# A change to a kernel

A Trainium2 kernel in raw Bass. Each change is traced through the code before it is run; then its result is given, and at the end why.

## The inputs

The reference program's inputs, by name, type and shape:

~~~text
x: float32 [16, 128, 256]
ctx_1024: float32 [16, 128, 256]
mask_Bx1xS2_ik1: int32 [16, 1, 128]
L0_ffn_in_proj_w: float32 [4, 768, 256]
L0_ffn_in_proj_b: float32 [4, 768]
L0_ffn_out_proj_w: float32 [4, 256, 256]
L0_ffn_out_proj_b: float32 [4, 256]
L0_ffn_ln1_w: float32 [4, 256]
L0_ffn_ln1_b: float32 [4, 256]
L0_ffn_lin1_w: float32 [4, 1024, 256]
L0_ffn_lin1_b: float32 [4, 1024]
L0_ffn_lin2_w: float32 [4, 256, 1024]
L0_ffn_lin2_b: float32 [4, 256]
L0_ffn_ln2_w: float32 [4, 256]
L0_ffn_ln2_b: float32 [4, 256]
L0_ffn_gate_w: float32 [4, 256]
L0_ffn_gate_b: float32 [4]
L1_xattn_Wq: float32 [256, 256]
L1_xattn_bq: float32 [256]
L1_xattn_Wk: float32 [256, 256]
L1_xattn_bk: float32 [256]
L1_xattn_Wv: float32 [256, 256]
L1_xattn_bv: float32 [256]
L1_xattn_Wo: float32 [256, 256]
L1_xattn_bo: float32 [256]
L1_ffn_index_b: int32 [512]
L1_ffn_index_t: int32 [512]
L1_ffn_sw1: float32 [128, 256]
L1_ffn_sb1: float32 [128]
L1_ffn_sw2: float32 [128, 256]
L1_ffn_sb2: float32 [128]
L1_ffn_sw3: float32 [256, 128]
L1_ffn_sb3: float32 [256]
L1_ffn_s_ln_g: float32 [128]
L1_ffn_s_ln_b: float32 [128]
L1_ffn_sg_w: float32 [1, 256]
L1_ffn_sg_b: float32 [1]
L1_ffn_eg_w: float32 [8, 256]
L1_ffn_eg_b: float32 [8]
L1_ffn_exp_bias: float32 [8]
L1_ffn_ew1: float32 [8, 128, 256]
L1_ffn_eb1: float32 [8, 128]
L1_ffn_ew2: float32 [8, 128, 256]
L1_ffn_eb2: float32 [8, 128]
L1_ffn_ew3: float32 [8, 256, 128]
L1_ffn_eb3: float32 [8, 256]
L1_ffn_sel_ln_g: float32 [128]
L1_ffn_sel_ln_b: float32 [128]
~~~

## The kernel

This version passes the check below. Parts that the changes do not touch are left out, as marked.

~~~python
import concourse.bass as bass
from concourse import mybir
from contextlib import ExitStack
B, S, D = 16, 128, 256
KC = D // 128
H, HD = 16, 16
E, TOPK = 4, 2
DFF = 1024
FC = DFF // 128
EM, HM, M = 8, 128, 512
MT = M // 128
UNITS = B * TOPK
# ... lines 13 to 20 left out
W_EXP = W_L2 + FC * D
W_ALL = E * W_EXP
QCH = W_ALL // (2 * B)
LOW = QCH // 2
LOWC = 256
OWN = 1
W_CAUS = KC * 4 * D
T_E12, T_E3 = 0, KC * EM * 2 * HM
T_ALL = T_E3 + EM * D
TCHUNKS = 12
# ... lines 31 to 34 left out
VC_V, VC_O, VC_SG, VC_SB, VC_ALL = 0, 256, 512, 640, 768
U_EG, U_EB, U_GB, U_XB = 0, 128, 256, 265
U_ALL = U_XB + EM
R_STAGE, R_TVEC, R_COMB = 512, 512 + 2 * TCH, V_EXP + 512
# ... lines 39 to 41 left out
C_ID, C_ME, C_MO, C_RNK4, C_ID4, C_RNK8, C_M, C_HALF, C_EPS, C_POW = 0, 128, 129, 130, 134, 138, 146, 150, 151, 152
C_NEG = C_POW + WORD
C_ALL = C_NEG + 1
K_SEL, K_CS, K_CT, K_ROW = 0, 512, 640, 768
NROW = E + 1
K_ALL = K_ROW + NROW
# ... lines 48 to 55 left out
def norm_of(u):
    k = prep_of(u)
    return None if k is None else (k, k % B)
stats_of = norm_of
def attends(n):
    return not isinstance(n, int) or n >= 0
def causal(n):
    return isinstance(n, int) and n >= UNITS
def encodes(u):
    return not isinstance(u, int) or 0 <= u < UNITS
# ... lines 66 to 72 stand in the diff
    AX = mybir.AxisListType
    ds = bass.ds
    stack = ExitStack()
    with stack:
        def sb(name, shape, dt=f32):
            return stack.enter_context(nc.sbuf_tensor(name, shape, dt))
        ps = stack.enter_context(nc.psum_tensor("ps", [128, 8, 512], f32))
        x = sb("x", [128, B * D])
        w_hi = sb("w_hi", [128, W_ALL], bf16)
        w_lo = sb("w_lo", [128, W_ALL], bf16)
        vec = sb("vec", [128, V_ALL])
        b1hl = sb("b1hl", [128, B_ALL], bf16)
        cst = sb("cst", [128, C_ALL])
        identb = sb("identb", [128, 128], bf16)
        kst = sb("kst", [128, K_ALL], bf16)
# ... lines 88 to 106 left out
        pT = sb("pT", [128, H, 128])
# ... lines 108 to 123 left out
        t2 = sb("t2", [128, D])
        t2s = (h[:, 256:512], t2[:, :])
        y2 = sb("y2", [128, D])
        st = sb("st", [128, 4, 6])
        mv = sb("mv", [128, 6, 2])
        rs = sb("rs", [128, 6, 1])
        junk = sb("junk", [128, 3])
# ... lines 131 to 144 left out
        vc = stage[:, :, :].rearrange("p a w -> p (a w)")[:, W_CAUS:W_CAUS + VC_ALL]
        tstage = vec[:, R_STAGE:R_STAGE + 2 * TCH].rearrange("p (a w) -> p a w", a=2)
        tvec = vec[:, R_TVEC:R_TVEC + U_ALL]
        acc, fin = x1b, x1
        v2 = (v, qk[:, :].rearrange("p (h k) -> p h k", k=32))
        x1b2 = (h[:, 0:D], x1b[:, :])
        sde = h[:, 768:768 + 2 * HM]
        s12_b, s3_b = vec[:, 0:2 * D].bitcast(bf16), vec[:, V_EXP:V_EXP + D].bitcast(bf16)
        s12_hi, s12_lo = s12_b[:, 0:KC * 2 * HM], s12_b[:, KC * 2 * HM:2 * KC * 2 * HM]
        s3_hi, s3_lo = s3_b[:, 0:D], s3_b[:, D:2 * D]
# ... lines 155 to 163 stand in the diff
            return stack.enter_context(nc.semaphore(name))
        (x_in0, x_in1, x_in2, ctx_in00, ctx_in01, ctx_in10, ctx_in11, ctx_in20, ctx_in21, cst_in, kst_in, mask_in, maskt_in,
         w_in0, w_in1, w_in2, w_in3, vec_in, b1_in, gw_in, wc_in, vc_in, tvec_in) = (sem(n) for n in (
             "x_in0", "x_in1", "x_in2", "ctx_in00", "ctx_in01", "ctx_in10", "ctx_in11", "ctx_in20", "ctx_in21", "cst_in",
             "kst_in", "mask_in", "maskt_in", "w_in0", "w_in1", "w_in2", "w_in3", "vec_in", "b1_in", "gw_in", "wc_in", "vc_in", "tvec_in"))
# ... lines 169 to 180 left out
        g_prod, g_log, g_fill, g_dve, g_exp, g_words, g_ready = (
# ... lines 182 to 189 left out
        (res1, l1_stats, l1_var, l1_veps, l1_rstd, l1_xn, l1_g, x1_ready, x1b_ready) = (
            sem(n) for n in ("res1", "l1_stats", "l1_var", "l1_veps", "l1_rstd", "l1_xn", "l1_g", "x1_ready",
                             "x1b_ready"))
# ... lines 193 to 197 left out
        c_ctx, sw_in, sw_hi, sw_ready, sv_in, tw_in0, tw_in1, tw_hi, tw_lo, s_comb, s_shared, s_out = (
            sem("c_" + n) for n in ("ctx", "sw_in", "sw_hi", "sw_ready", "sv_in", "tw_in0", "tw_in1", "tw_hi", "tw_lo",
# ... lines 200 to 204 left out
        tg_in, tb_in, idx_in, row_in, tg_hi, tg_split, d_gidx, d_sidx, d_idx, d_gather, d_gshared, d_chain, d_fin, d_out = (
            sem("d_" + n) for n in ("tg_in", "tb_in", "idx_in", "row_in", "tg_hi", "tg_split", "gidx", "sidx", "idx", "gather", "gshared",
                                    "chain", "fin", "out"))
        d_xT, d_xhi, d_xsplit, d_gl, d_gb, d_ge, d_sel, d_diff, d_we, d_oT, d_oTs = (
            x1T_psum, x1T_hi, x1T_split, h_a, h_b, hh_a, hh_b, hl_a, hl_b, ff_psum, res2)
# ... lines 210 to 215 stand in the diff
        tg_l = sb("tg_l", [128, KC, EM + 1], bf16)
        tb = v[0:EM, :, :].rearrange("p h k -> p (h k)")
        ids = sb("ids", [128, 10, MT])
        gidx = sb("gidx", [128, MT], i32)
        sidx = sb("sidx", [128, MT], i32)
# ... lines 221 to 227 stand in the diff
        free += MT * EM * 128
        xm = w_hi[:, free:free + 2 * EM * 2 * KC * 128].rearrange("p (a e c k) -> p a e c k", a=2, e=EM, k=128)
        free += 2 * EM * 2 * KC * 128
        zm = w_hi[:, free:free + 2 * EM * 2 * 128].rearrange("p (a e c k) -> p a e c k", a=2, e=EM, k=128)
        xT = w_lo[:, T_ALL:T_ALL + MT * 2 * KC * 128].rearrange("p (t c k) -> p t c k", t=MT, k=128)
        zT = w_lo[:, T_ALL + 2048:T_ALL + 2560].rearrange("p (a c k) -> p a c k", a=2, k=128)
        ident = cst[:, C_ID:C_ID + 128]
# ... lines 235 to 252 left out
        block = stack.enter_context(nc.Block())
        @block.sync
        def _(sp):
            sp.dma_start(x[:, 0:2 * D], x_d[:, 0:2 * D]).then_inc(x_in0, 16)
            sp.dma_start(cst[:, :], cst_d).then_inc(cst_in, 16)
# ... lines 258 to 266 left out
            sp.dma_start(kraw, kst_d).then_inc(kst_in, 16)
            sp.dma_start(x[:, 4 * D:], x_d[:, 4 * D:]).then_inc(x_in2, 16)
            sp.dma_start(idx_i[:, 0, :], ib_d).then_inc(idx_in, 16)
            sp.dma_start(idx_i[:, 1, :], it_d).then_inc(idx_in, 16)
            for c0, width, rows_f in b1f:
                sp.dma_start(rows_f, b1_d[:, c0:c0 + width]).then_inc(b1_in, 16)
            sp.dma_start(s12_raw, sw_d[:, 0:KC * 2 * HM]).then_inc(sw_in, 16)
            sp.dma_start(s3_raw, sw_d[:, KC * 2 * HM:]).then_inc(sw_in, 16)
            sp.dma_start(s12_bias, sv_d[:, 0:D].broadcast_to([128, D])).then_inc(sv_in, 16)
            sp.dma_start(s3_bias, sv_d[:, D:2 * D].broadcast_to([128, D])).then_inc(sv_in, 16)
            sp.wait_ge(cst_ready, 1)
            def bias_rows(e):
                sp.dma_start(vec[:, ds(e * V_EXP + 2 * D, V_EXP - 2 * D)],
                             vec_d[:, ds(e * V_EXP + 2 * D, V_EXP - 2 * D)].broadcast_to([128, V_EXP - 2 * D])).then_inc(vec_in, 16)
# ... lines 281 to 305 left out
            sp.dma_start(vc, vc_d.broadcast_to([128, VC_ALL])).then_inc(vc_in, 16)
            sp.wait_ge(a_x, B)
            sp.dma_start(ctxc[:, :], ctx_d[:, 0:D]).then_inc(c_ctx, 16)
            def next_weights(c, j):
                sp.wait_ge(tw_lo, c - 1)
# ... lines 311 to 314 left out
            def put_tokens(b):
                sp.wait_ge(s_y, b + A1)
                sp.dma_start(comb_d[ds(b * S, S), 0:D], x[:, ds(b * D, D)]).then_inc(s_comb, 16)
                sp.dma_start(comb_d[ds(b * S, S), D:2 * D], t1[:, :]).then_inc(s_comb, 16)
            def put_shared(b):
                sp.wait_ge(s_sum, b + A1)
                sp.dma_start(shared_d[ds(b * S, S), :], acc[:, :]).then_inc(s_shared, 16)
                sp.dma_start(out[ds(b * S, S), :], fin[:, :]).then_inc(s_out, 16)
# ... lines 323 to 329 left out
            sp.dma_start(tstage[:, 0, :], tw_d[:, 0:TCH]).then_inc(tw_in0, 16)
            sp.dma_start(tstage[:, 1, :], tw_d[:, TCH:2 * TCH]).then_inc(tw_in1, 16)
            sp.dma_start(tvec, tvec_d.broadcast_to([128, U_ALL])).then_inc(tvec_in, 16)
# ... lines 333 to 340 stand in the diff
                    put_tokens(i * 2 + (j - 1) if j else (i - 1) * 2 + 1)
                    put_shared((i - 2) * 2 + j)
                    next_context(i * 2 + (j + 3))
                    next_weights((i - 1) * 2 + j, j)
# ... lines 345 to 357 stand in the diff
            sp.wait_ge(d_out, 16 * MT)
        def word_of(engine, g):
            return engine.value_load(words[0:1, ds(g, 1)], min_val=0, max_val=4 ** WORD - 1)
# ... lines 361 to 363 left out
        def _(pe):
            mm = nc.tensor.matmul
# ... lines 366 to 600 left out
            def sh_z(b):
                pe.wait_ge(s_z, b + A1)
                transposed(lambda c: h[:, 512:512 + HM], 6, 256, 1).then_inc(s_zT, 1)
            def sh_out(b, follows):
                pe.wait_ge(s_zsplit, b + A1)
                pe.wait_ge(s_hb, follows + A1)
                split_products(ps[:, 7, 0:D], lambda c: hh[:, 0, :], lambda c: hl[:, 0, :],
                               lambda c: s3_hi, lambda c: s3_lo, 1).then_inc(s_o, 1)
            def block(n, slot, ex, kp, next_k=None, fetch=None):
                m, f, g = n + 1, n - 1, n - 2
                causal_n, causal_m = causal(n), causal(m)
                if not isinstance(m, int) or m > 2:
                    pe.wait_ge(hl_b, m - 2)
                projection_v(None if causal_m else ex(1)[0])
                if encodes(g):
                    second(g, 1, ex(-2)[0])
                if attends(n):
                    values(n, slot, 0)
                    values(n, slot, 1)
                if encodes(f):
                    pe.wait_ge(v_sb, m + 1)
                    x1_transposes(f)
                if encodes(g):
                    second(g, 0, ex(-2)[0])
                if fetch is not None:
                    fetch()
                if attends(n):
                    o_rows(n)
                scores(m, causal_m)
                if kp is not None:
                    pe.wait_ge(qk_split, m + 1)
                    prep(kp, isinstance(kp, int) and kp >= B)
                if encodes(f):
                    hidden(f, 1, *ex(-1))
                if attends(n):
                    o_transposes(n)
                if encodes(f):
                    hidden(f, 0, *ex(-1))
                shift_transpose(m)
                if attends(n):
                    out_proj(n, None if causal_n else ex(0)[0])
                if next_k is not None:
                    pe.wait_ge(qk_split, m + 1)
                    base, e = (None, E) if causal(n + 2) else ex(2)
                    projection_qk(next_k, base, e)
                scores_T(m, causal_m)
            def block_c(b, slot, ex=None):
# ... lines 648 to 692 left out
            pe.wait_ge(g_words, 1)
# ... lines 694 to 703 left out
            for n in range(-1, UNITS + 1):
                if n == UNITS - 2:
                    pe.wait_ge(wc_ready, 1)
# ... lines 707 to 739 stand in the diff
            def chosen_products(dst, bias, t, masked, chunks, w0, stride):
                mm(dst, ohT[:, 128 * t:128 * t + 128], bias, start=True, stop=False)
                for e in range(EM):
                    for c in range(chunks):
                        w = slice(w0 + c * stride + D * e, w0 + c * stride + D * e + D)
                        mm(dst, masked[:, e, c, :], w_hi[:, w], start=False, stop=False)
                        mm(dst, masked[:, e, chunks + c, :], w_hi[:, w], start=False, stop=False)
                        last = mm(dst, masked[:, e, c, :], w_lo[:, w], start=False, stop=(e == EM - 1 and c == chunks - 1))
# ... lines 748 to 753 stand in the diff
                pe.wait_ge(d_z, D1 + t)
# ... lines 755 to 768 stand in the diff
            A = nc.scalar.activation
            def copy(dst, src):
                return nc.scalar.copy(dst, src)
            act.dma_start(mask_i, mask_d.broadcast_to([PIECES, B * S])).then_inc(mask_in, 16)
# ... lines 773 to 776 left out
            act.dma_start(gate_b[:, :], gb_d.broadcast_to([128, E])).then_inc(gw_in, 16)
            act.wait_ge(cst_in, 16)
            copy(identb[:, :], ident)
            def both_evict(i):
                for j in range(2):
                    act.wait_ge(a_T, i * 2 + (j + 1))
                    copy(yca[j], ps[:, 4 * j, :]).then_inc(a_hi, 1)
            def weights_high(i, q):
                act.wait_ge(w_in[q], i * 16 + 16)
                copy(w_hi[:, ds(i * (4 * QCH) + q * QCH, QCH)], stage[:, q, :]).then_inc(w_hi_ready, 1)
# ... lines 787 to 791 left out
            def mask_diagonals(i):
                if i == 0:
                    act.wait_ge(mask_ready, 16)
                for j in range(2):
                    b = i * 2 + j
                    A(diag[j], ident, ACT.Copy, scale=m01[:, b:b + 1]).then_inc(a_split, 1)
            def probs_evict(i):
                act.wait_ge(a_pT, i * 2 + 2)
                copy(h[:, 512:768], ps[:, 2 + 4 * (i % 2), 0:256]).then_inc(a_pTs, 2)
# ... lines 801 to 803 left out
            for i in range(PAIRS):
# ... lines 805 to 814 left out
                if i == 0:
                    act.wait_ge(kst_in, 16)
                    copy(kst[:, :], kraw).then_inc(cst_ready, 1)
# ... lines 818 to 824 left out
            copy(ycT_hi[:, 0:KC, :], ps[:, 4, 0:D].rearrange("p (c k) -> p c k", k=128)).then_inc(yT_hi, 1)
# ... lines 826 to 828 left out
            copy(wc_hi, wc_raw).then_inc(wc_hi_ready, 1)
# ... lines 830 to 856 left out
            def oo(u):
                act.wait_ge(oo_psum, u + 1)
                copy(ooh[:, :, :], ps[:, 5, 0:D].rearrange("p (c k) -> p c k", k=128)).then_inc(oo_hi, 1)
            def x1_hi(u):
                act.wait_ge(x1T_psum, u + 1)
                copy(xh[:, :, :], ps[:, 6, 0:D].rearrange("p (c k) -> p c k", k=128)).then_inc(x1T_hi, 1)
# ... lines 863 to 866 left out
            def block(n, kp):
                m, f = n + 1, n - 1
                if attends(n):
                    exps(n)
                qk_hi(m)
                if attends(n):
                    o_evict(n)
                if encodes(f):
                    x1_hi(f)
                if kp is not None:
                    prep(kp, 2 * KC if isinstance(kp, int) and kp >= B else KC)
                if encodes(f):
                    relu(f, 1)
                if attends(n):
                    oo(n)
                shift(m)
                if encodes(f):
                    relu(f, 0)
            def tw(c, turn, j):
                act.wait_ge(tw_in1 if j else tw_in0, turn * 16)
                copy(w_hi[:, ds(c * TCH, TCH)], tstage[:, j, :]).then_inc(tw_hi, 1)
            def sh_y(b):
                act.wait_ge(s_yT, b + A1)
                copy(xh[:, :, :], ps[:, 6, 0:D].rearrange("p (c k) -> p c k", k=128)).then_inc(s_yhi, 1)
            def sh_e(b):
# ... lines 892 to 894 left out
                A(sde[:, 0:HM], h[:, 0:HM], ACT.Tanh, scale=0.5).then_inc(s_e, 1)
            def sh_zhi(b):
                act.wait_ge(s_zT, b + A1)
                copy(hh[:, 0, :], ps[:, 6, 256:256 + HM]).then_inc(s_zhi, 1)
            def block_c(b, weights=None):
                n, m = b + UNITS, b + (UNITS + 1)
                if served(b):
                    exps(n)
                if served(b + 1):
                    qk_hi(m)
                if served(b):
                    o_evict(n)
                if served(b - 1):
                    sh_y(b - 1)
                if weights is not None:
                    tw(*weights)
                if served(b):
                    oo(n)
                if served(b + 1):
                    shift(m)
                if served(b - 3):
                    sh_zhi(b - 3)
                if served(b + 2):
                    prep(b + (B + 2), 2 * KC)
                if served(b - 1):
# ... lines 920 to 926 stand in the diff
            copy(tg_h[:, :, :], tg[:, :, :]).then_inc(tg_hi, 1)
            for i in range(2):
                act.wait_ge(d_xT, D1 + i)
                copy(xT[:, 2 * i:2 * i + 2, 0:KC, :],
# ... lines 931 to 936 stand in the diff
            act.wait_ge(d_diff, D1)
# ... lines 938 to 946 stand in the diff
                act.wait_ge(d_zT, D1 + t)
                copy(zT[:, t % 2, 0, :], ps[:, 4 + t % 2, 0:HM]).then_inc(d_zhi, 1)
            for step, t in ((choice, 0), (choice, 1), (choice, 2), (hidden_exp, 0), (choice, 3), (hidden_exp, 1),
                            (z_hi, 0), (hidden_exp, 2), (z_hi, 1), (hidden_exp, 3), (z_hi, 2), (z_hi, 3)):
                step(t)
        @block.vector
        def _(dve):
            tt, ts, stt, cp = (nc.vector.tensor_tensor, nc.vector.tensor_scalar, nc.vector.scalar_tensor_tensor,
                               nc.vector.tensor_copy)
            def stats(src, i, n, done_stats, done_var):
                nc.vector.memset(junk[:, 0:1], 0.0)
                nc.vector.bn_stats(st[:, i, :], src).then_inc(done_stats, 1)
                dve.wait_ge(done_stats, n + 1)
                nc.vector.memset(junk[:, 1:2], 0.0)
                nc.vector.bn_aggr(mv[:, i, :], st[:, i, :]).then_inc(done_var, 1)
            def normalized(dst, src, i):
                return ts(dst, src, mv[:, i, 0:1], rs[:, i, :], ALU.subtract, ALU.mult)
            nc.vector.memset(ones[:, :], 1.0).then_inc(ones_ready, 1)
            nc.vector.memset(junk[:, 0:1], 0.0).then_inc(s_shared, 16)
            nc.vector.memset(junk[:, 1:2], 0.0).then_inc(s_out, 16)
            nc.vector.memset(dsm[:, 7, 0:1], 0.0).then_inc(a_g, 16)
            dve.wait_ge(s_shared, 16)
# ... lines 969 to 976 left out
            def pair_tokens(i):
                for j in range(2):
# ... lines 979 to 981 left out
                    normalized(ya[j][:, :], tokens_of(i)[j], j).then_inc(a_q, 1)
            def masked_keys(c0, c1):
                ts(neg[:, c0:c1], mask_i[:, c0:c1], 0.0, cst[0:PIECES, C_NEG:C_NEG + 1], ALU.is_equal, ALU.mult).then_inc(neg_ready, 8)
            def pair_maxima(i):
# ... lines 986 to 989 left out
                ts(mx[:, 2:4], mx[:, 0:2], -SCALE_A, None, ALU.mult).then_inc(a_bias, 2)
            def pair_sums(i):
# ... lines 992 to 994 left out
                ts(mx[:, 8:10], mx[:, 6:8], KEEP, None, ALU.mult).then_inc(a_keep, 2)
            def pair_x(i):
# ... lines 997 to 1000 left out
                for j in range(2):
                    stt(xb[j], ps[:, 3 + 4 * (i % 2), D * j:D * j + D], mx[:, 8 + j:9 + j], xb[j], ALU.mult, ALU.add).then_inc(a_x, 1)
            def gate_stats(i):
                slot = 2 + 2 * (i % 2)
                for j in range(2):
                    dve.wait_ge(a_x, i * 2 + (j + 1))
                    nc.vector.memset(junk[:, 0:1], 0.0)
                    nc.vector.bn_stats(st[:, 2 + j, :], tokens_of(i)[j]).then_inc(a_gstats, 1)
# ... lines 1009 to 1019 left out
            def weights_quarter(i):
                dve.wait_ge(w_hi_ready, i * 4 + OWN + 1)
                c0 = i * (4 * QCH) + OWN * QCH
# ... lines 1023 to 1126 left out
            def y_of(xb, k, used):
                dve.wait_ge(y_rstd, k + 1)
                if used is not None:
                    dve.wait_ge(yT_psum, k)
                    dve.wait_ge(ybo_ready, used)
                normalized(y[:, :], xb, 0).then_inc(y_ready, 1)
# ... lines 1133 to 1159 left out
            def o_norm(u):
                dve.wait_ge(o_row, u + 1)
                rows = ps[:, 5, :].rearrange("p (h k) -> p h k", k=32)
# ... lines 1163 to 1206 left out
            words_dve = []
            def bias_of(u):
                return vec[:, ds(digit(words_dve[u // WORD], u % WORD) * V_EXP + (V_QKV + 2 * D), D)]
            def at(b):
                return x[:, ds(b * D, D)]
# ... lines 1212 to 1215 left out
            def block(n, slot, bias_m, add_b, ks, kp):
# ... lines 1217 to 1282 left out
            def sh_gnorm(b):
                dve.wait_ge(s_grs, b + A1)
                if not isinstance(b, int) or b > 0:
                    dve.wait_ge(s_gg, b + (A1 - 1))
                normalized(h[:, 640:640 + HM], h[:, 3 * HM:4 * HM], 3).then_inc(s_gn, 1)
            def sh_zlow(b):
                dve.wait_ge(s_zhi, b + A1)
                tt(hl[:, 0, :], ps[:, 6, 256:256 + HM], hh[:, 0, :], ALU.subtract).then_inc(s_zsplit, 1)
            def sh_sum(b):
                dve.wait_ge(s_o, b + A1)
                dve.wait_ge(s_shared, b * 16 + 16)
                tt(acc[:, :], ps[:, 7, 0:D], s3_bias, ALU.add).then_inc(s_sh, 1)
            def block_c(b, slot):
# ... lines 1296 to 1338 left out
                    sh_bias(b - 1)
                if served(b + 2):
                    y_low(b + (B + 2), 2 * KC)
# ... lines 1342 to 1358 stand in the diff
                ins.then_inc(d_idx, 1)
                dve.wait_ge(d_idx, links[0])
            def rows_of(src_b, src_t, fb, ft, tmp, flat, key):
                for src, f, size in ((src_b, fb, B), (src_t, ft, S)):
                    i_link(cp(f, src))
                    i_link(ts(tmp, f, 0.0, float(size), ALU.is_lt, ALU.mult))
                    i_link(tt(f, f, tmp, ALU.add))
                i_link(ts(tmp, fb, 0.0, None, ALU.is_lt))
                i_link(ts(flat, fb, float(B - 1), None, ALU.is_gt))
                i_link(tt(tmp, tmp, flat, ALU.add))
                i_link(ts(flat, ft, 0.0, None, ALU.is_lt))
                i_link(tt(tmp, tmp, flat, ALU.add))
                i_link(ts(flat, ft, float(S - 1), None, ALU.is_gt))
                i_link(tt(tmp, tmp, flat, ALU.add))
                i_link(ts(key, tmp, float(4 * B * S), None, ALU.mult))
                i_link(ts(fb, fb, 0.0, float(B - 1), ALU.max, ALU.min))
                i_link(ts(ft, ft, 0.0, float(S - 1), ALU.max, ALU.min))
# ... lines 1376 to 1387 stand in the diff
            for i in range(2):
# ... lines 1389 to 1394 stand in the diff
                ins.then_inc(d_chain, 1)
                dve.wait_ge(d_chain, step[0])
            def per_token(k):
                return dsm[:, k, :].rearrange("p (t o) -> p t o", o=1).broadcast_to([128, MT, EM])
            def const_t(c0, n, src):
                return src[:, c0:c0 + n].rearrange("p (o e) -> p o e", o=1).broadcast_to([128, MT, n])
            dve.wait_ge(d_gl, D1)
            tt(dg[:, 0, :, :], ps[:, 3, 0:16 * MT].rearrange("p (t k) -> p t k", k=16)[:, :, 0:EM + 1],
               const_t(U_GB, EM + 1, tvec), ALU.add).then_inc(d_gb, 1)
            dve.wait_ge(d_ge, D1)
            link(ts(dg[:, 2, :, :], dg[:, 1, :, :], 1.0, None, ALU.add))
            link(nc.vector.reciprocal(dg[:, 3, :, :], dg[:, 2, :, :]))
            link(tt(dg[:, 4, :, 0:EM], dg[:, 3, :, 1:EM + 1], const_t(U_XB, EM, tvec), ALU.add))
            link(nc.vector.tensor_reduce(dsm[:, 0, :], dg[:, 4, :, 0:EM], AX.X, ALU.max))
            link(tt(dg[:, 5, :, 0:EM], dg[:, 4, :, 0:EM], per_token(0), ALU.is_equal))
            link(tt(dg[:, 6, :, 0:EM], dg[:, 5, :, 0:EM], const_t(C_RNK8, EM, cst), ALU.mult))
# ... lines 1411 to 1416 stand in the diff
            dve.wait_ge(d_we, D1)
            link(ts(dsm[:, 5, :], dsm[:, 4, :], 1.0, None, ALU.add))
            link(nc.vector.reciprocal(dsm[:, 4, :], dsm[:, 5, :]))
            link(ts(dsm[:, 5, :], dsm[:, 4, :], -1.0, 1.0, ALU.mult, ALU.add))
            def mask_tokens(t):
                dve.wait_ge(d_ohb, D1 + t)
                if t >= 2:
                    dve.wait_ge(d_h, D1 + t - 2)
                oh = ohb[:, t, :, :].rearrange("p e (o k) -> p e o k", o=1)
                tt(xm[:, t % 2], xT[:, t, :, :].rearrange("p (o c) k -> p o c k", o=1).broadcast_to([128, EM, 2 * KC, 128]),
                   oh.broadcast_to([128, EM, 2 * KC, 128]), ALU.mult).then_inc(d_xm, 1)
# ... lines 1428 to 1440 stand in the diff
                dve.wait_ge(d_zsplit, D1 + t)
                oh = ohb[:, t, :, :].rearrange("p e (o k) -> p e o k", o=1)
# ... lines 1443 to 1449 stand in the diff
                         comb[:, t * 3 * D:t * 3 * D + D], ALU.mult, ALU.add))
# ... lines 1451 to 1475 stand in the diff
            tt = nc.gpsimd.tensor_tensor
            def rstd(i, n, var, veps, done):
                pool.wait_ge(var, n)
                tt(rs[:, i, :], mv[:, i, 1:2], cst[:, C_EPS:C_EPS + 1], ALU.add).then_inc(veps, 1)
                pool.wait_ge(veps, n)
                tt(rs[:, i, :], rs[:, i, :], halves, ALU.pow).then_inc(done, 1)
# ... lines 1482 to 1484 left out
            def pair_roots(i):
                pool.wait_ge(a_var, i * 2 + 2)
                tt(rs[:, 0:2, :], mv[:, 0:2, 1:2], both(cst[:, C_EPS:C_EPS + 1]), ALU.add).then_inc(a_veps, 2)
# ... lines 1488 to 1525 left out
            def at(b):
                return x[:, ds(b * D, D)]
# ... lines 1528 to 1548 left out
            def affine2(u, base):
                pool.wait_ge(l2_xn, u + 1)
                tt(y2[:, :], y2[:, :], vec[:, ds(base + V_G2, D)], ALU.mult).then_inc(l2_g, 1)
                pool.wait_ge(l2_g, u + 1)
                tt(y2[:, :], y2[:, :], vec[:, ds(base + V_B2, D)], ALU.add).then_inc(y2_ready, 1)
            def block(n, slot, ex, kp, km):
                m, f = n + 1, n - 1
                if encodes(f):
                    rstd(1, n, l1_var, l1_veps, l1_rstd)
                if kp is not None:
                    y_root(kp)
                if causal(m):
                    x_bias(m - UNITS, 1 - slot)
                else:
                    y_bias(m, km, 1 - slot, ex(1))
                if encodes(f):
                    affine1(f, ex(-1))
                    x1_bias(f, 1 - slot, ex(-1))
                if encodes(n - 3):
                    rstd(2, n - 2, l2_var, l2_veps, l2_rstd)
                    affine2(n - 3, ex(-3))
            def tw(c, j):
                pool.wait_ge(tw_hi, c + 1)
                tt(w_lo[:, ds(c * TCH, TCH)], tstage[:, j, :], w_hi[:, ds(c * TCH, TCH)], ALU.subtract).then_inc(tw_lo, 1)
            def sh_affine(b):
# ... lines 1574 to 1576 left out
                tt(h[:, 512:512 + HM], h[:, 640:640 + HM], vc[:, VC_SG:VC_SG + HM], ALU.mult).then_inc(s_gg, 1)
                pool.wait_ge(s_gg, b + A1)
                tt(h[:, 512:512 + HM], h[:, 512:512 + HM], vc[:, VC_SB:VC_SB + HM], ALU.add).then_inc(s_z, 1)
            def sh_sum(b):
                pool.wait_ge(s_sh, b + A1)
                pool.wait_ge(s_out, b * 16 + 16)
                tt(fin[:, :], acc[:, :], at(b), ALU.add).then_inc(s_sum, 1)
            def block_c(b, slot, ex=None, weights=None, between=None):
                n = b + UNITS
                if served(b - 1):
                    rstd(1, b + (A1 - 1), s_var, s_veps, s_rstd)
                if between is not None:
                    between()
                if ex is not None:
                    rstd(2, n - 2, l2_var, l2_veps, l2_rstd)
                    affine2(n - 3, ex)
                if served(b - 3):
                    rstd(3, b + (A1 - 3), s_gvar, s_gveps, s_grs)
                    sh_affine(b - 3)
                if served(b + 3):
                    y_root(b + (B + 3))
                if served(b + 1):
                    x_bias(b + 1, 1 - slot)
                if served(b - 4):
                    sh_sum(b - 4)
                if weights is not None:
                    tw(*weights)
            pool.wait_ge(vec_in, 16 * E)
            pool.wait_ge(vc_in, 16)
            pool.wait_ge(g_words, 1)
            words_pool = [word_of(pool, 0)]
            def base_of(u):
                return digit(words_pool[u // WORD], u % WORD) * V_EXP
            for n in range(-1, UNITS + 1):
                block(n, n % 2, lambda j: base_of(n + j), prep_of(n + 2), batch_of(n + 1))
# ... lines 1612 to 1619 stand in the diff
                                                 ).then_inc(done, 16)
            def gather_tokens():
                pool.wait_ge(s_comb, 16 * 2 * B)
                pool.wait_ge(d_gidx, 1)
# ... lines 1624 to 1632 stand in the diff
                pool.wait_ge(d_gn, t + D1)
# ... lines 1634 to 1642 stand in the diff
                pool.wait_ge(d_fin, t + 1)
                nc.gpsimd.indirect_dma_start(out=out[:, :],
                                             out_offset=bass.IndirectOffsetOnAxis(ap=sidx[:, t:t + 1], axis=0),
                                             in_=finD[:, t * D:(t + 1) * D], in_offset=None,
                                             bounds_check=B * S - 1, oob_is_err=False).then_inc(d_out, 16)
# ... lines 1648 to 1671 left out
    return c, k, np.arange(M, dtype=np.float32)[None, :]
# ... lines 1673 to 1675 left out
def kernel(**inputs):
# ... lines 1677 to 1681 left out
    at = {k[9:]: v for k, v in a.items() if k.startswith("L1_xattn_")}
    f1 = {k[7:]: v for k, v in a.items() if k.startswith("L1_ffn_")}
# ... lines 1684 to 1690 left out
    vc = cat([at["bv"], at["bo"], f1["s_ln_g"], f1["s_ln_b"]])[None, :]
# ... lines 1692 to 1698 left out
    tvec = cat([f1["sel_ln_g"], f1["sel_ln_b"],
                f1["sg_b"], f1["eg_b"], f1["exp_bias"]])[None, :]
    tg = cat([f1["sg_w"], f1["eg_w"]]).T.reshape(KC, 128, EM + 1).transpose(1, 0, 2)
    tb = cat([f1["eb1"], f1["eb2"], f1["eb3"]], axis=1)
    cst, kst, pos = _consts(np)
    arrays = {
        "x": tokens(a["x"]), "ctx": tokens(a["ctx_1024"]), "mask": a["mask_Bx1xS2_ik1"].reshape(1, B * S),
        "maskt": a["mask_Bx1xS2_ik1"].reshape(B, S).T,
        "w": w, "wc": wc, "vec": vec, "vc": vc, "b1": b1,
# ... lines 1708 to 1714 stand in the diff
    args = [nc.dram_tensor(k, v.shape, mybir.dt.from_np(v.dtype), kind="ExternalInput").ap() for k, v in arrays.items()]
    out = nc.dram_tensor("out", (B * S, D), mybir.dt.float32, kind="ExternalOutput").ap()
    comb = nc.dram_tensor("comb", (B * S, 2 * D), mybir.dt.float32, kind="Internal").ap()
    shared = nc.dram_tensor("shared", (B * S, D), mybir.dt.float32, kind="Internal").ap()
# ... lines 1719 to 1721 left out
~~~

## The check

Each version is built for the chip and then run in the instruction-level simulator with its race detector on. The run must end, and the outputs must be finite and agree with the reference within bounds. A version can fail by a data race, a semaphore race, a deadlock, NaN or inf, wrong values, a read of memory that it has not written, or a refusal by the build. The simulator fills memory that was never written with NaN and refuses most reads of bytes that still belong to an earlier tile.

## Change 1, to the kernel above

~~~diff
--- before.py
+++ after.py
@@ -66,7 +66,7 @@
 def served(b):
     return not isinstance(b, int) or 0 <= b < B
 def encoder_kernel(nc, x_d, ctx_d, mask_d, maskt_d, w_d, wc_d, vec_d, vc_d, b1_d, gw_d, gb_d, sw_d, sv_d, tw_d, tvec_d, tg_d, tb_d,
-                   ib_d, it_d, ibr_d, itr_d, cst_d, kst_d, pos_d, out, comb_d, shared_d):
+                   ib_d, it_d, cst_d, kst_d, pos_d, out, comb_d, shared_d):
     f32, bf16, i32 = mybir.dt.float32, mybir.dt.bfloat16, mybir.dt.int32
     ALU = mybir.AluOpType
     ACT = mybir.ActivationFunctionType
@@ -155,9 +155,8 @@
         s12_raw, s3_raw = vec[:, 2 * V_EXP:2 * V_EXP + KC * 2 * HM], vec[:, 3 * V_EXP:3 * V_EXP + D]
         s12_bias, s3_bias = vec[:, 3 * V_EXP + D:3 * V_EXP + 2 * D], vec[:, V_EXP + D:V_EXP + 2 * D]
         comb = vec[:, R_COMB:R_COMB + MT * 3 * D]
-        rows = w_lo[:, W_ALL - 16 * M:].bitcast(f32).rearrange("p (k m) -> p k m", m=M)
-        row_i, row_f, pos = rows[:, 0:2, :].bitcast(i32), rows[:, 2:4, :], rows[:, 4, :]
-        row_tmp, row_flat, row_key = rows[:, 5, :], rows[:, 6, :], rows[:, 7, :]
+        rows = w_lo[:, W_ALL - 4 * M:].bitcast(f32).rearrange("p (k m) -> p k m", m=M)
+        pos, row_tmp = rows[:, 0, :], rows[:, 1, :]
         finD = vec[:, R_FIN:R_FIN + MT * D]
         idx_i = sb("idx_i", [128, 2, MT], i32)
         def sem(name):
@@ -210,6 +209,7 @@
         d_bc, d_ohb, d_xm, d_h, d_e, d_var, d_veps, d_rstd, d_gn, d_gg, d_z, d_zT, d_zhi, d_zsplit, d_zm, d_o = (
             l1_stats, l1_var, l1_veps, l1_rstd, l1_xn, l2_var, l2_veps, l2_rstd, l2_xn, l2_g, l1_g, x1_ready, x1b_ready,
             l2_stats, y2_ready, x_acc)
+        d_keys = g_prod
         A1, D1 = B + 1, UNITS + 1
         tg = sb("tg", [128, KC, EM + 1])
         tg_h = sb("tg_h", [128, KC, EM + 1], bf16)
@@ -221,7 +221,8 @@
         dg = stage[:, 0, 0:9 * MT * (EM + 1)].rearrange("p (k t e) -> p k t e", k=9, t=MT)
         dsm = sb("dsm", [128, 8, MT])
         de = y2
-        ohT = h[0:EM, 512:512 + M]
+        flat_pT = pT[:, :, :].rearrange("p h q -> p (h q)")
+        hD, sum_odd, ohT = flat_pT[:, 0:4 * HM], flat_pT[:, 512:512 + D], flat_pT[0:EM, 1024:1024 + M]
         ohTb = o[0:EM, :].bitcast(bf16)
         free = T_ALL
         ohb = w_hi[:, free:free + MT * EM * 128].rearrange("p (t e k) -> p t e k", t=MT, k=128)
@@ -333,8 +334,6 @@
             sp.dma_start(tg[:, :, :], tg_d).then_inc(tg_in, 16)
             put_tokens(2)
             next_context(6)
-            sp.dma_start(row_i[:, 0, :], ibr_d.broadcast_to([128, M])).then_inc(row_in, 16)
-            sp.dma_start(row_i[:, 1, :], itr_d.broadcast_to([128, M])).then_inc(row_in, 16)
             sp.dma_start(pos, pos_d.broadcast_to([128, M])).then_inc(row_in, 16)
             with sp.Fori(LOOP_C // 2, LOOP_C_END // 2) as i:
                 for j in range(2):
@@ -345,13 +344,14 @@
             for b in range(LOOP_C_END, B + 4):
                 if served(b - 1):
                     put_tokens(b - 1)
+                if b == B:
+                    sp.wait_ge(oT_psum, UNITS + B)
+                    sp.dma_start(tb, tb_d).then_inc(tb_in, 16)
                 put_shared(b - 4)
                 if served(b + 3):
                     next_context(b + 3)
                 if b - 2 < TCHUNKS:
                     next_weights(b - 2, b % 2)
-            sp.wait_ge(oT_psum, UNITS + B)
-            sp.dma_start(tb, tb_d).then_inc(tb_in, 16)
             sp.wait_ge(s_comb, 16 * 2 * B)
             sp.wait_ge(s_shared, 16 * (B + 1))
             sp.wait_ge(s_out, 16 * (B + 1))
@@ -707,33 +707,41 @@
                 fetch = n % WORD == WORD - 4 and n // WORD + 1 < UNITS // WORD
                 block(n, n % 2, lambda j: ex_of(n + j), prep_of(n + 2), batch_of(n + 2) if n < UNITS else None,
                       (lambda: words_pe.append(word_of(pe, n // WORD + 1))) if fetch else None)
-            for b in range(1, B + 4):
+            for b in range(1, B + 2):
                 block_c(b, b % 2, ex_of(UNITS - 1)[0] if b == 1 else None)
-            pe.wait_ge(tw_lo, TCHUNKS)
-            pe.wait_ge(tw_hi, TCHUNKS)
+            pe.wait_ge(d_gidx, 1)
+            pe.wait_ge(pT_b, UNITS + B)
+            for t in range(MT):
+                last = mm(ps[:, 0, 128 * t:128 * t + 128], ids[:, 4, t:t + 1].broadcast_to([128, 128]), ident,
+                          start=True, stop=True)
+            last.then_inc(d_keys, 1)
             pe.wait_ge(d_gather, 16 * MT)
             for t in range(MT):
                 last = transposed(lambda c: comb[:, t * 3 * D + D + 128 * c:t * 3 * D + D + 128 * c + 128], 4 + t // 2,
                                   256 * (t % 2), KC)
                 if t % 2:
                     last.then_inc(d_xT, 1)
+            sh_out(B - 2, B - 1)
             pe.wait_ge(tg_split, 1)
             for t in range(MT):
                 pe.wait_ge(d_xsplit, D1 + t // 2)
                 last = split_products(ps[:, 3, 16 * t:16 * t + EM + 1], lambda c: xT[:, t, c, :],
                                       lambda c: xT[:, t, KC + c, :], lambda c: tg_h[:, c, :], lambda c: tg_l[:, c, :], KC)
             last.then_inc(d_gl, 1)
+            sh_z(B - 1)
             pe.wait_ge(d_sel, D1)
             for t in range(MT):
                 last = nc.tensor.transpose(ps[0:EM, 4, 128 * t:128 * t + 128], dg[:, 7, t, 0:EM], ident)
             last.then_inc(d_oT, 1)
             pe.wait_ge(d_oTs, D1 + 1)
             pe.wait_ge(tb_in, 16)
+            pe.wait_ge(tw_lo, TCHUNKS)
+            pe.wait_ge(tw_hi, TCHUNKS)
             def choice(t):
                 if t > 0:
                     pe.wait_ge(d_ohb, D1 + t - 1)
                 for e in range(EM):
-                    last = mm(ps[:, 6 + e // 4, 128 * (e % 4):128 * (e % 4) + 128],
+                    last = mm(ps[:, 2 + e // 4, 128 * (e % 4):128 * (e % 4) + 128],
                               identb[0:EM, e:e + 1].broadcast_to([EM, 128]), ohTb[:, 128 * t:128 * t + 128],
                               start=True, stop=True)
                 last.then_inc(d_bc, 1)
@@ -748,6 +756,8 @@
                 return last
             def chosen_hidden(t):
                 pe.wait_ge(d_xm, D1 + t)
+                if t >= 2:
+                    pe.wait_ge(d_e, D1 + t - 2)
                 chosen_products(ps[:, t % 2, 0:2 * HM], tb[:, 0:2 * HM], t, xm[:, t % 2], KC, T_E12,
                                 EM * 2 * HM).then_inc(d_h, 1)
             def chosen_z(t):
@@ -755,14 +765,20 @@
                 transposed(lambda c: y[:, 128 * (t % 2):128 * (t % 2) + 128], 4 + t % 2, 0, 1).then_inc(d_zT, 1)
             def chosen_out(t):
                 pe.wait_ge(d_zm, D1 + t)
+                if t == 0:
+                    pe.wait_ge(d_ohb, D1 + MT - 1)
                 if t >= 2:
                     pe.wait_ge(d_fin, t - 1)
                 chosen_products(ps[:, 2 + t % 2, 0:D], tb[:, 2 * HM:2 * HM + D], t, zm[:, t % 2], 1, T_E3,
                                 0).then_inc(d_o, 1)
             assert MT == 4
-            for step, t in ((choice, 0), (choice, 1), (chosen_hidden, 0), (choice, 2), (chosen_hidden, 1), (choice, 3),
-                            (chosen_z, 0), (chosen_hidden, 2), (chosen_out, 0), (chosen_z, 1), (chosen_hidden, 3),
-                            (chosen_out, 1), (chosen_z, 2), (chosen_out, 2), (chosen_z, 3), (chosen_out, 3)):
+            choice(0)
+            choice(1)
+            chosen_hidden(0)
+            sh_out(B - 1, B - 1)
+            for step, t in ((choice, 2), (chosen_hidden, 1), (choice, 3), (chosen_hidden, 2), (chosen_z, 0),
+                            (chosen_hidden, 3), (chosen_z, 1), (chosen_out, 0), (chosen_z, 2), (chosen_out, 1),
+                            (chosen_z, 3), (chosen_out, 2), (chosen_out, 3)):
                 step(t)
         @block.scalar
         def _(act):
@@ -920,7 +936,7 @@
                     sh_e(b - 1)
             for n in range(-1, UNITS + 1):
                 block(n, prep_of(n + 2))
-            for b in range(1, B + 4):
+            for b in range(1, B + 2):
                 c = b - LOOP_C
                 block_c(b, (c, c // 2 + 1, c % 2) if 0 <= c < TCHUNKS else None)
             act.wait_ge(tg_in, 16)
@@ -931,6 +947,7 @@
                      ps[:, 4 + i, :].rearrange("p (t c k) -> p t c k", t=2, k=128)).then_inc(d_xhi, 1)
             act.wait_ge(d_gb, D1)
             A(dg[:, 1, :, :], dg[:, 0, :, :], ACT.Exp, scale=-1.0).then_inc(d_ge, 1)
+            sh_zhi(B - 1)
             act.wait_ge(d_oT, D1)
             copy(ohTb, ps[0:EM, 4, :]).then_inc(d_oTs, 1)
             copy(ohT, ps[0:EM, 4, :]).then_inc(d_oTs, 1)
@@ -938,9 +955,11 @@
             A(dsm[:, 4, :], dsm[:, 3, :], ACT.Exp, scale=-1.0).then_inc(d_we, 1)
             def choice(t):
                 act.wait_ge(d_bc, D1 + t)
-                copy(ohb[:, t, :, :], ps[:, 6:8, :].rearrange("p a (e k) -> p (a e) k", k=128)).then_inc(d_ohb, 1)
+                copy(ohb[:, t, :, :], ps[:, 2:4, :].rearrange("p a (e k) -> p (a e) k", k=128)).then_inc(d_ohb, 1)
             def hidden_exp(t):
                 act.wait_ge(d_h, D1 + t)
+                if t >= 2:
+                    act.wait_ge(d_var, D1 + t - 2)
                 copy(qk[:, 256 * (t % 2):256 * (t % 2) + 256], ps[:, t % 2, 0:2 * HM])
                 A(de[:, HM * (t % 2):HM * (t % 2) + HM], ps[:, t % 2, 0:HM], ACT.Tanh, scale=0.5).then_inc(d_e, 1)
             def z_hi(t):
@@ -1342,17 +1361,6 @@
                 if served(b + 3):
                     y_of(at(b + 3), b + (B + 3), UNITS)
             dve.wait_ge(vec_in, 16 * E)
-            dve.wait_ge(g_words, 1)
-            words_dve.append(word_of(dve, 0))
-            for n in range(-1, UNITS + 1):
-                if n == UNITS - 1:
-                    dve.wait_ge(vc_in, 16)
-                block(n, n % 2, vc[:, VC_V:VC_V + D] if causal(n + 1) else bias_of(n + 1), (n - 4) // 2, stats_of(n + 3),
-                      norm_of(n + 2))
-            y_of(at(3), B + 3, UNITS)
-            dve.wait_ge(sv_in, 32)
-            for b in range(1, B - 1):
-                block_c(b, b % 2)
             links = [0]
             def i_link(ins):
                 links[0] += 1
@@ -1376,12 +1384,36 @@
                 i_link(ts(fb, fb, float(S), None, ALU.mult))
                 i_link(tt(flat, fb, ft, ALU.add))
                 i_link(tt(key, key, flat, ALU.add))
-            dve.wait_ge(idx_in, 32)
-            rows_of(idx_i[:, 0, :], idx_i[:, 1, :], ids[:, 0, :], ids[:, 1, :], ids[:, 2, :], ids[:, 3, :], ids[:, 4, :])
-            i_link(cp(gidx[:, :], ids[:, 3, :]))
-            nc.vector.memset(junk[:, 2:3], 0.0).then_inc(d_gidx, 1)
-            for b in range(B - 1, B + 4):
+            def token_rows():
+                dve.wait_ge(idx_in, 32)
+                rows_of(idx_i[:, 0, :], idx_i[:, 1, :], ids[:, 0, :], ids[:, 1, :], ids[:, 2, :], ids[:, 3, :], ids[:, 4, :])
+                i_link(cp(gidx[:, :], ids[:, 3, :]))
+                nc.vector.memset(junk[:, 2:3], 0.0).then_inc(d_gidx, 1)
+            def last_of_equal(t):
+                i_link(stt(row_tmp, ps[:, 0, :], ids[:, 4, t:t + 1], pos, ALU.is_equal, ALU.mult))
+                i_link(nc.vector.tensor_reduce(ids[:, 5, t:t + 1], row_tmp, AX.X, ALU.max))
+            def stored_rows():
+                i_link(tt(ids[:, 6, :], ids[:, 5, :], cst[:, C_M:C_M + MT], ALU.is_gt))
+                i_link(ts(ids[:, 7, :], ids[:, 6, :], float(4 * B * S), None, ALU.mult))
+                i_link(tt(ids[:, 8, :], ids[:, 7, :], ids[:, 4, :], ALU.add))
+                i_link(cp(sidx[:, :], ids[:, 8, :]))
+                nc.vector.memset(junk[:, 0:1], 0.0).then_inc(d_sidx, 1)
+            token_rows()
+            dve.wait_ge(g_words, 1)
+            words_dve.append(word_of(dve, 0))
+            for n in range(-1, UNITS + 1):
+                if n == UNITS - 1:
+                    dve.wait_ge(vc_in, 16)
+                block(n, n % 2, vc[:, VC_V:VC_V + D] if causal(n + 1) else bias_of(n + 1), (n - 4) // 2, stats_of(n + 3),
+                      norm_of(n + 2))
+            y_of(at(3), B + 3, UNITS)
+            dve.wait_ge(sv_in, 32)
+            for b in range(1, B + 2):
                 block_c(b, b % 2)
+            dve.wait_ge(row_in, 16)
+            dve.wait_ge(d_keys, 2)
+            for t in range(3):
+                last_of_equal(t)
             dve.wait_ge(tvec_in, 16)
             dve.wait_ge(tg_hi, 1)
             tt(tg_l[:, :, :], tg[:, :, :], tg_h[:, :, :], ALU.subtract).then_inc(tg_split, 1)
@@ -1389,6 +1421,8 @@
                 dve.wait_ge(d_xhi, D1 + i)
                 tt(xT[:, 2 * i:2 * i + 2, KC:2 * KC, :], ps[:, 4 + i, :].rearrange("p (t c k) -> p t c k", t=2, k=128),
                    xT[:, 2 * i:2 * i + 2, 0:KC, :], ALU.subtract).then_inc(d_xsplit, 1)
+            sh_gnorm(B - 1)
+            sh_sum(B - 2)
             step = [0]
             def link(ins):
                 step[0] += 1
@@ -1411,6 +1445,7 @@
             link(nc.vector.tensor_reduce(dsm[:, 1, :], dg[:, 6, :, 0:EM], AX.X, ALU.max))
             tt(dg[:, 7, :, 0:EM], dg[:, 6, :, 0:EM], per_token(1), ALU.is_equal).then_inc(d_sel, 1)
             dve.wait_ge(d_sel, D1)
+            sh_zlow(B - 1)
             link(tt(dg[:, 8, :, 0:EM], dg[:, 7, :, 0:EM], dg[:, 3, :, 1:EM + 1], ALU.mult))
             link(nc.vector.tensor_reduce(dsm[:, 2, :], dg[:, 8, :, 0:EM], AX.X, ALU.add))
             tt(dsm[:, 3, :], dg[:, 3, :, 0], dsm[:, 2, :], ALU.subtract).then_inc(d_diff, 1)
@@ -1428,13 +1463,13 @@
             def gated(t):
                 h12 = qk[:, 256 * (t % 2):256 * (t % 2) + 256]
                 dve.wait_ge(d_e, D1 + t)
-                link(stt(h[:, 0:HM], de[:, HM * (t % 2):HM * (t % 2) + HM], 1.0, h12[:, 0:HM], ALU.add, ALU.mult))
-                link(stt(h[:, 2 * HM:3 * HM], h[:, 0:HM], 0.5, h12[:, HM:2 * HM], ALU.mult, ALU.mult))
-                link(nc.vector.bn_stats(st[:, 2, :], h[:, 2 * HM:3 * HM]))
+                link(stt(hD[:, 0:HM], de[:, HM * (t % 2):HM * (t % 2) + HM], 1.0, h12[:, 0:HM], ALU.add, ALU.mult))
+                link(stt(hD[:, 2 * HM:3 * HM], hD[:, 0:HM], 0.5, h12[:, HM:2 * HM], ALU.mult, ALU.mult))
+                link(nc.vector.bn_stats(st[:, 2, :], hD[:, 2 * HM:3 * HM]))
                 nc.vector.bn_aggr(mv[:, 2, :], st[:, 2, :]).then_inc(d_var, 1)
             def gated_norm(t):
                 dve.wait_ge(d_rstd, D1 + t)
-                normalized(h[:, 3 * HM:4 * HM], h[:, 2 * HM:3 * HM], 2).then_inc(d_gn, 1)
+                normalized(hD[:, 3 * HM:4 * HM], hD[:, 2 * HM:3 * HM], 2).then_inc(d_gn, 1)
             def mask_z(t):
                 dve.wait_ge(d_zhi, D1 + t)
                 tt(zT[:, t % 2, 1, :], ps[:, 4 + t % 2, 0:HM], zT[:, t % 2, 0, :], ALU.subtract).then_inc(d_zsplit, 1)
@@ -1443,7 +1478,7 @@
                 tt(zm[:, t % 2], zT[:, t % 2, :, :].rearrange("p (o c) k -> p o c k", o=1).broadcast_to([128, EM, 2, 128]),
                    oh.broadcast_to([128, EM, 2, 128]), ALU.mult).then_inc(d_zm, 1)
             def final(t):
-                shared = (t2, acc)[t % 2]
+                shared = (t2, sum_odd)[t % 2]
                 if t == 0:
                     dve.wait_ge(d_gshared, 16 * MT)
                 link(stt(shared[:, :], comb[:, t * 3 * D + 2 * D:(t + 1) * 3 * D], dsm[:, 4, t:t + 1],
@@ -1451,25 +1486,14 @@
                 dve.wait_ge(d_o, D1 + t)
                 stt(finD[:, t * D:(t + 1) * D], ps[:, 2 + t % 2, 0:D], dsm[:, 5, t:t + 1], shared[:, :],
                     ALU.mult, ALU.add).then_inc(d_fin, 1)
-            def keys_as_rows(t):
-                dve.wait_ge(row_in, 16 * 3)
-                rows_of(row_i[:, 0, :], row_i[:, 1, :], row_f[:, 0, :], row_f[:, 1, :], row_tmp, row_flat,
-                        row_key)
-            def last_of_equal(t):
-                i_link(stt(row_tmp, row_key, ids[:, 4, t:t + 1], pos, ALU.is_equal, ALU.mult))
-                i_link(nc.vector.tensor_reduce(ids[:, 5, t:t + 1], row_tmp, AX.X, ALU.max))
-            def stored_rows(t):
-                i_link(tt(ids[:, 6, :], ids[:, 5, :], cst[:, C_M:C_M + MT], ALU.is_gt))
-                i_link(ts(ids[:, 7, :], ids[:, 6, :], float(4 * B * S), None, ALU.mult))
-                i_link(tt(ids[:, 8, :], ids[:, 7, :], ids[:, 4, :], ALU.add))
-                i_link(cp(sidx[:, :], ids[:, 8, :]))
-                nc.vector.memset(junk[:, 0:1], 0.0).then_inc(d_sidx, 1)
-            for step_of, t in ((mask_tokens, 0), (mask_tokens, 1), (keys_as_rows, None), (gated, 0),
-                               (mask_tokens, 2), (gated_norm, 0), (mask_z, 0), (gated, 1), (mask_tokens, 3),
-                               (gated_norm, 1), (last_of_equal, 0), (mask_z, 1), (gated, 2), (gated_norm, 2),
-                               (last_of_equal, 1), (final, 0), (mask_z, 2), (gated, 3), (gated_norm, 3),
-                               (last_of_equal, 2), (final, 1), (mask_z, 3), (last_of_equal, 3), (stored_rows, None),
-                               (final, 2), (final, 3)):
+            mask_tokens(0)
+            mask_tokens(1)
+            sh_sum(B - 1)
+            last_of_equal(3)
+            stored_rows()
+            for step_of, t in ((mask_tokens, 2), (gated, 0), (gated_norm, 0), (mask_tokens, 3), (gated, 1), (mask_z, 0),
+                               (gated_norm, 1), (gated, 2), (mask_z, 1), (gated_norm, 2), (gated, 3), (mask_z, 2),
+                               (gated_norm, 3), (final, 0), (mask_z, 3), (final, 1), (final, 2), (final, 3)):
                 step_of(t)
         @block.gpsimd
         def _(pool):
@@ -1612,8 +1636,8 @@
                 if n % WORD == WORD - 3 and n // WORD + 1 < UNITS // WORD:
                     words_pool.append(word_of(pool, n // WORD + 1))
             y_root(B + 3)
-            def gather(c0, c1, rows_d, done):
-                for t in range(MT):
+            def gather(c0, c1, rows_d, done, tiles=range(MT)):
+                for t in tiles:
                     nc.gpsimd.indirect_dma_start(out=comb[:, t * 3 * D + c0:t * 3 * D + c1], out_offset=None,
                                                  in_=rows_d[:, :],
                                                  in_offset=bass.IndirectOffsetOnAxis(ap=gidx[:, t:t + 1], axis=0)
@@ -1624,9 +1648,7 @@
                 gather(0, 2 * D, comb_d, d_gather)
             for b in range(1, B + 4):
                 c = b - LOOP_C
-                block_c(b, b % 2, base_of(UNITS + b - 3) if b < 3 else None, (c, c % 2) if 0 <= c < TCHUNKS else None, gather_tokens if b == B else None)
-            pool.wait_ge(s_shared, 16 * (B + 1))
-            gather(2 * D, 3 * D, shared_d, d_gshared)
+                block_c(b, b % 2, base_of(UNITS + b - 3) if b < 3 else None, (c, c % 2) if 0 <= c < TCHUNKS else None, gather_tokens if b == B + 2 else None)
             pool.wait_ge(tvec_in, 16)
             for t in range(MT):
                 rstd(2, t + D1, d_var, d_veps, d_rstd)
@@ -1634,9 +1656,12 @@
                 if t >= 2:
                     pool.wait_ge(d_zT, t + D1 - 2)
                 z = y[:, 128 * (t % 2):128 * (t % 2) + 128]
-                tt(z, h[:, 3 * HM:4 * HM], tvec[:, U_EG:U_EG + HM], ALU.mult).then_inc(d_gg, 1)
+                tt(z, hD[:, 3 * HM:4 * HM], tvec[:, U_EG:U_EG + HM], ALU.mult).then_inc(d_gg, 1)
                 pool.wait_ge(d_gg, t + D1)
                 tt(z, z, tvec[:, U_EB:U_EB + HM], ALU.add).then_inc(d_z, 1)
+                if t in (1, 2):
+                    pool.wait_ge(s_shared, 16 * (B + 1))
+                    gather(2 * D, 3 * D, shared_d, d_gshared, (2 * t - 2, 2 * t - 1))
             pool.wait_ge(d_sidx, 1)
             pool.wait_ge(s_out, 16 * (B + 1))
             for t in range(MT):
@@ -1708,7 +1733,7 @@
         "gw": f0["gate_w"].T.reshape(KC, 128, E).transpose(1, 0, 2), "gb": f0["gate_b"][None, :],
         "sw": sw, "sv": sv, "tw": tw, "tvec": tvec, "tg": tg, "tb": tb,
         "ib": f1["index_b"].reshape(MT, 128).T, "it": f1["index_t"].reshape(MT, 128).T,
-        "ibr": f1["index_b"][None, :], "itr": f1["index_t"][None, :], "cst": cst, "kst": kst, "pos": pos,
+        "cst": cst, "kst": kst, "pos": pos,
     }
     arrays = {f"in_{k}": np.ascontiguousarray(v) for k, v in arrays.items()}
     nc = bacc.Bacc("TRN2", target_bir_lowering=False, num_devices=1)
~~~

### Trace

1. The hunks, in order.
   - Inputs `ibr`/`itr` are dropped. `rows` shrinks from 16·M to the last 4·M bf16 columns of `w_lo` (2048 columns, two f32 rows): `pos` and `row_tmp`.
   - `d_keys = g_prod` is added. `hD`, `sum_odd` and `ohT` move into `pT` at columns 0:512, 512:768 and 1024:1536.
   - SP: the `row_i` loads go, and the `tb` load moves to b == B.
   - PE: `block_c` stops after b = 17. Key rows go into bank 0, `choice` into banks 2 and 3. `sh_out(14)`, `sh_z(15)` and `sh_out(15)` are placed by hand, and new waits on `d_e` and `d_ohb` are added.
   - ACT: `sh_zhi(15)` is placed by hand, with banks 2:4 and a `d_var` wait.
   - DVE: `token_rows` comes first; `last_of_equal` reads `ps[:, 0, :]`; `sh_gnorm(15)`, `sh_sum(14)`, `sh_zlow(15)` and `sh_sum(15)` are placed by hand.
   - Pool: the token gather is at b == B+2, and the shared gather is split over t = 1, 2.

2. Are the key rows right? `mm(ps[:, 0, 128t:...], ids[:, 4, t:t+1].broadcast_to([128,128]), ident)` gives out[m, n] = Σk ids[k]·I[k,n] = key of token 128t+n, in every partition. `index_b.reshape(MT,128).T` matches that column order. Keys are integers of at most 4·8192+2047, so fp32 holds them. Four `start=True` writes in one bank are harmless: the Trainium skill's PSUM page says `first_mm` clears bits, not data, and nothing accumulates here. `ids` is complete because `d_gidx` follows the linked `cp`. Operands are fp32 SBUF in, fp32 PSUM out. Legal.

3. Does `d_keys >= 2` fit? It needs `g_prod` to stand at exactly 1 beforehand. The gate code is left out; the initial gate runs once, and `g_words` is likewise waited at 1. No printed line contradicts this.

4. `pos` now lies in the last 2048 columns, the layer-2 weights of expert 3. Are they still read? `second` for unit 31 belongs to `block_c(1)`, which takes the `ex` argument. SP issues the `pos` load after `put_tokens(2)`, which waits `s_y >= 2+17`. That output needs attention work PE issues later than `block_c(1)`. The load is ordered. `row_in` now receives 16, and DVE waits 16.

5. Bank 0 gets a second user: `chosen_hidden(0)` writes `ps[:, 0, 0:256]`, yet `last_of_equal(3)` is issued after `mask_tokens(0)`, whose `d_xm` releases that write. Is it a race? DVE's preceding `sh_sum(15)` waits `s_o`, incremented by `sh_out(15)`, which PE issues after `chosen_hidden(0)`. Matmuls complete in program order per the Trainium skill's TensorE page, so the overwrite always precedes the read. The next bank-0 write, `chosen_hidden(2)`, waits `d_xm` of `mask_tokens(2)`, issued after `last_of_equal(3)` and its linked wait. Nothing writes during the read.

6. Is the value then wrong? Columns 0:256 hold hidden values, columns 256:512 hold keys. For tile 3 a token's own column is 384..511 with its own `pos`, so the maximum is at least 384. A chance match in columns 0..255 gives at most 255. Non-matches multiply to 0, and the hidden values are finite. The maximum is unchanged. Tiles 0..2 were read before, with `i_link` waits ahead of `mask_tokens(0)`.

7. One remainder: ACT's `hidden_exp(0)` also reads bank 0, and no wait orders it against `last_of_equal(3)`. Both are reads, so no bytes conflict, though the PSUM page counts simultaneous reads of a bank by two engines as a collision. ACT must first finish `choice(2)`, a 1024-column copy whose matmuls PE issues only after `sh_out(15)`; DVE needs a 256-wide add and then its 512-wide read. The estimated spans are apart, but this is spacing, not order. It stays open as a risk.

8. Removed blocks b = 18, 19. Printed pieces: ACT `sh_zhi(b-3)` is replaced; Pool still runs to b = 19. DVE's `sh_gnorm`, `sh_zlow` and `sh_sum` are each supplied. Whether the gate statistics of batch 15 fall by block 17 lies in left-out lines 1296 to 1338.

9. Does the tail deadlock?
   - Pool b = 18 gathers after `s_comb` 512; `put_tokens(15)` is at SP b = 16. PE makes `d_xT`, ACT `d_xhi`, DVE `sh_gnorm(15)` (Pool's `rstd(3)` follows the gather issue), Pool `s_z`, PE `sh_z(15)`, ACT `sh_zhi(15)`, DVE `sh_zlow(15)` after its own `d_sel`.
   - PE `sh_out(14)` precedes the `d_xsplit` wait, so `sh_sum(14)` is fed. It needs `put_shared(13)`, at SP b = 17, fed by Pool b = 17.
   - `sh_sum(15)` needs `put_shared(14)`, at SP b = 18, fed by Pool b = 18.
   No cycle.

10. Bank 7: does `sh_out(14)` overwrite before `sh_sum(13)` has read? PE has passed `d_gather`. Pool issued those gathers after its b = 17 `sh_sum(13)`, which waited `s_sh`. `sh_out(15)` follows the `d_sel` wait, behind DVE's linked chain after `sh_sum(14)`, and DVE's queue is in order. Bank 6: `sh_z(15)` follows `sh_out(14)`, which waited `s_zsplit` of batch 14.

11. Final phase. PE: h2, z0, h3, z1, o0, z2, o1, z3, o2, o3. DVE: mt2, g0, gn0, mt3, g1, mz0, gn1, g2, mz1, gn2, g3, mz2, gn3, f0, mz3, f1, f2, f3. o2 waits `d_fin` 1 (f0) and o3 waits 2 (f1), each issued before DVE needs them. g2 needs `d_e(2)`: ACT does z_hi(0), then hidden_exp(2), whose `d_var(0)` is past. z2 needs gn2, issued after mz1, which needs z1 only. gn(t) always follows mz(t-1), so Pool has finished reading `hD[:, 384:512]`. The chain closes.

12. Banks 2 and 3: `choice(0)` follows `d_oTs`, after the bank-3 logits were read (`d_gb`). `chosen_out(0)` waits `d_ohb` of tile 3. Good.

13. Aliases: `ohT` is written after the last attention, and `hD` later. `sum_odd` avoids `acc`, and `h` stays free for `sh_gnorm(15)`. Shared gathers: t = 1 loads tiles 0, 1 and t = 2 tiles 2, 3; 64 increments meet `final(0)`. The `tb` wait at SP b = 16 follows `put_tokens(15)`, itself later than that `oT_psum` increment.

14. Forecast: a pass. The riskiest new access is `last_of_equal(3)` on the partly overwritten bank 0; `sh_sum(15)`'s wait on `s_o` orders it and the `pos` maximum makes it harmless. Remaining doubt: the unordered ACT/DVE reads of bank 0, the count in `g_prod`, and the left-out `block_c` bodies.

Verdict before the run: it passes the check (chance of passing: 73 in 100).

### Result

The version failed with a data race.

~~~text
PsumBankConflict: PSUM bank conflict (core 0): Activation READ(ps) and the earlier DVE READ(ps) both use PSUM bank 0, partitions 0-31, and nothing orders them: the earlier instruction is DVE instruction #1755 and engine Activation is only synchronized with DVE instructions through #1752.
Prior Instruction I-26322 : DVE TensorScalarPtr out=[dt.float32@w_lo_set+11776:[[12288, 128], [1, 512]]] in=[dt.float32@ps_set:[[4096, 128], [1, 512]], dt.float32@ids_set+19:[[40, 128], [1, 1]], dt.float32@w_lo_set+11264:[[12288, 128], [1, 512]]] op0=AluOpType.is_equal reverse0=False op1=AluOpType.mult reverse1=False apply_transpose=False is_tensor_scalar_addr=False is_scalar_tensor_tensor=True is_tensor_tensor_scan=False negate_second_output=False  update:S[d_idx]++1
Current Instruction I-22468 : ACT TensorCopy wait:S[l1_rstd]>=33 out=[dt.float32@qk_set:[[512, 128], [1, 256]]] in=[dt.float32@ps_set:[[4096, 128], [1, 256]]] 
~~~

## Trying a fix

Step 7 found it: DVE #1755 is `last_of_equal(3)` on bank 0, and ACT's `hidden_exp(0)`, waiting `l1_rstd` 33, knows DVE only through #1752. Reading ahead of `mask_tokens(0)`, whose `d_xm` releases `chosen_hidden(0)`, orders both engines without a new wait and also prevents the key overwrite.

~~~diff
--- before.py
+++ after.py
@@ -1487,8 +1487,8 @@
                 stt(finD[:, t * D:(t + 1) * D], ps[:, 2 + t % 2, 0:D], dsm[:, 5, t:t + 1], shared[:, :],
                     ALU.mult, ALU.add).then_inc(d_fin, 1)
+            last_of_equal(3)
             mask_tokens(0)
             mask_tokens(1)
             sh_sum(B - 1)
-            last_of_equal(3)
             stored_rows()
             for step_of, t in ((mask_tokens, 2), (gated, 0), (gated_norm, 0), (mask_tokens, 3), (gated, 1), (mask_z, 0),
~~~

The bank read now completes at its `i_link` wait before `mask_tokens(0)`; the chain `d_xm`, `chosen_hidden(0)`, `d_h` then orders `hidden_exp(0)` after it. `d_idx` still counts in program order, the keys were already awaited through `d_keys`, and no new cross-engine wait arises, so no cycle. The printed reads of banks 2 to 7 look ordered. A later fault that this one hid, in the final phase or a left-out line, remains the risk. Chance of passing: 86 in 100.

The patched version passed the check.

The pass confirms the cure: the bank-0 read and its `i_link` wait now finish before `mask_tokens(0)`, so `d_xm` orders both PE's overwrite and ACT's read after them. It was not run on a chip. In exchange `mask_tokens(0)` now waits for the fourth tile's read; `stored_rows()` keeps its later place. No further place to mend shows in the printed lines.

## Why change 1 failed

The deciding rule stands on the Trainium skill's PSUM page: two engines on one bank and quadrant collide, reads against reads included. Where they overlap in time a chip raises `PSUM_COLLISION`, and readers mostly get wrong data. That overlap on a chip was not run.

Before the change `last_of_equal` read `row_key`, a row in SBUF, so these DVE reads used no PSUM bank at all.

The trace in hindsight. Step 7 reached the exact pair: "no wait orders it against `last_of_equal(3)`". It cited the read-against-read rule and rightly called the gap "spacing, not order", yet kept the pair only as a risk, and step 14 forecast a pass. The check's race detector judges order, so an unordered pair was already the finding.

The spacing itself was unchecked too. It counted a 256-wide add and left out `dve.wait_ge(s_shared, b * 16 + 16)` in `sh_sum(15)`. That is a wait for the `put_shared(14)` DMA, which can hold DVE back while ACT runs on to `hidden_exp(0)`.

Steps 5 and 6 hold: PE's overwrite comes before the DVE read in the failing version, and the maximum survives it. But step 14's phrase "orders it and the `pos` maximum makes it harmless" answers only the PE write and the values, not the second reader.

To carry over. When a PSUM access comes behind the signal that lets another engine reuse its bank, check it against every other user of that bank, readers too. If no chain of waits orders two engines' uses of one bank and quadrant, take that as a failure whatever the estimated timing.
